# A change to a kernel

A Trainium2 kernel in raw Bass. Each change is traced through the code before it is run; then its result is given, and at the end why.

## The inputs

From the reference program:

~~~python
kernel_name = 'mk_flamingo_gated_d1_seqx_r4_6d3a7f'
~~~

The reference program's inputs, by name, type and shape:

~~~text
x: float32 [16, 128, 256]
ctx_1024: float32 [16, 128, 256]
g_xattn: float32 [1]
g_ffn: float32 [1]
L0_xattn_Wq: float32 [256, 256]
L0_xattn_Wk: float32 [256, 256]
L0_xattn_Wv: float32 [256, 256]
L0_xattn_Wo: float32 [256, 256]
L0_ffn_w1: float32 [1024, 256]
L0_ffn_conv_w: float32 [1024, 1, 3]
L0_ffn_conv_b: float32 [1024]
L0_ffn_w2: float32 [256, 1024]
~~~

## The kernel

This version passes the check below. Parts that the changes do not touch are left out, as marked.

~~~python
from contextlib import ExitStack
import concourse.bass as bass
from concourse import mybir
F32 = mybir.dt.float32
F32R = mybir.dt.float32r
BF16 = mybir.dt.bfloat16
F16 = mybir.dt.float16
ALU = mybir.AluOpType
ACT = mybir.ActivationFunctionType
AX = mybir.AxisListType
P = 128
NB = 16
D = 256
KD = D // P
NH = 16
DH = D // NH
HID = 1024
NC_ = HID // P
# ... lines 19 to 23 left out
SB = 4
# ... lines 25 to 38 left out
TILES = {s: [2 * (s - SB - 2), 2 * (s - SB - 2) + 1] for s in range(SB + 2, NB)}
# ... lines 40 to 42 left out
LAST = NB - SB
FOLDED = (NGRP - 1) * NC_
OPENED = {v: [v + 4] for v in range(LAST - 4)}
OPENED.update({LAST - 3: [LAST, LAST + 1], LAST - 2: [LAST + 2], LAST - 1: [LAST + 3]})
# ... lines 47 to 50 left out
def seq(i):
    return 0 <= i < NB
def build(nc, x, ctxT, wqT, wkT, wvT, woT, w1T, w2T, cwb, gates, out):
    with ExitStack() as stack:
# ... lines 55 to 61 left out
        ones = sb("ones", [P, P])
# ... lines 63 to 69 left out
        wo = sb("wo", [P, KD * D])
        w1f = sb("w1f", [P, KD * HID])
        w2f = sb("w2f", [P, NC_ * D])
        w1q = sb("w1q", [P, KD * HID], BF16)
        w2q = sb("w2q", [P, NC_ * D], F16)
# ... lines 75 to 80 left out
        gate_row = sb("gate_row", [1, 2])
        gate = sb("gate", [P, 2])
        abs_sum = sb("abs_sum", [P, 4])
# ... lines 84 to 117 left out
        xqT = sb("xqT", [P, KD * LAST * P], BF16)
        deq = sb("deq", [P, LAST * P])
# ... lines 120 to 122 left out
        w1r = sb("w1r", [P, KD * HID], F32R)
# ... lines 124 to 126 left out
        y = sb("y", [P, NB * HID])
        z = [y[:, v * HID:(v + 1) * HID] for v in range(NB)]
        zmax = sb("zmax", [P, 4 * NB])
        zdeq = sb("zdeq", [P, NB])
        zq = [sb(f"zq{i}", [P, HID], F16) for i in range(ZQ)]
        zqT = [sb(f"zqT{i}", [P, HID], F16) for i in range(2)]
        ps_max = ps("ps_max", 1024)
        ps_score = ps("ps_score", 1024)
        ps_proj = ps("ps_proj", 1024)
        ps_av = ps("ps_av", 512)
# ... lines 137 to 141 left out
        ps_uT = ps_av
# ... lines 143 to 146 left out
        ps_setup = ps_h[:, 0:4]
# ... lines 148 to 151 left out
        ps_f = ps_av[:, 0:D]
# ... lines 153 to 157 left out
        wk_in, wv_in, wq_in, wo_in = sem("wk_in"), sem("wv_in"), sem("wq_in"), sem("wo_in")
        small_in, gate_in, w1_in, w2_in = (
            sem("small_in"), sem("gate_in"), sem("w1_in"), sem("w2_in"))
        abs_done, gate_ready, sums_ready, gate_done, mean_done, scale_done, deq_done = (
            [sem(f"abs_done{i}") for i in range(2)], sem("gate_ready"), sem("sums_ready"), sem("gate_done"), sem("mean_done"),
            sem("scale_done"), sem("deq_done"))
        wq1_step, wq2_step, w1q_done, w2q_done = sem("wq1_step"), sem("wq2_step"), sem("w1q_done"), sem("w2q_done")
# ... lines 165 to 169 left out
        xT_ready, xT_done, k_ready, v_ready, k_done, v_done, q_ready, q_done = (
            sem("xT_ready"), sem("xT_done"), sem("k_ready"), sem("v_ready"), sem("k_done"), sem("v_done"), sem("q_ready"), sem("q_done"))
        max_ready, max_done, mT_ready, shift_done, score_ready, exp_done = (
            sem("max_ready"), sem("max_done"), sem("mT_ready"), sem("shift_done"), sem("score_ready"), sem("exp_done"))
# ... lines 174 to 180 left out
        total_done, mean1_done, squares_done, ones_done, ident16_done, sh1_done, sh2_done = sem("total_done"), sem("mean1_done"), sem("squares_done"), sem("ones_done"), sem("ident16_done"), sem("sh1_done"), sem("sh2_done")
# ... lines 182 to 189 left out
        def y_tile(T):
            G, c = divmod(T, NC_)
            return y[:, G * SB * HID:(G + 1) * SB * HID].rearrange("p (s c n) -> p c s n", s=SB, c=NC_)[:, c]
        def by_sequence(tile):
            return tile.rearrange("p (s n) -> p s n", n=P)
        def last_half(half, d):
            return half[:, :].rearrange("p (k n) -> p k n", n=GT)[:, :, (d - LAST) * P:(d - LAST + 1) * P]
# ... lines 197 to 207 left out
            return 16 * (i // CB + 1)
        @block.sync
        def _(sp):
            def load_x(i):
                sp.dma_start(xres[:, i * D:(i + 1) * D], x[i * P:(i + 1) * P, :]).then_inc(x_in[i], 16)
            def load_c(i):
                wait(sp, v_ready, i - CB + 1)
                sp.dma_start(cin[i % CB][:, :], ctxT[i * P:(i + 1) * P, :]).then_inc(c_in[i % CB], 16)
            tiled = "(k p) n -> p k n"
            def load_w(dst, src, k, done):
                sp.dma_start(dst[:, :].rearrange("p (k n) -> p k n", k=k), src.rearrange(tiled, p=P)).then_inc(done, 16)
# ... lines 219 to 236 stand in the diff
                load_c(i)
            for v in range(NB):
                sp.wait_ge(res_done, v + 1)
                sp.dma_start(out[v * P:(v + 1) * P, :], xres[:, v * D:(v + 1) * D]).then_inc(stored, 16)
            sp.wait_ge(stored, 16 * NB)
        @block.gpsimd
        def _(gp):
            gp.memset(ident[:, :], 0.0).then_inc(ident_zero, 1)
            gp.memset(minus_half[:, :], -0.5).then_inc(const_done, 1)
            gp.memset(ones16[:, :], 1.0).then_inc(half_const, 1)
# ... lines 247 to 254 left out
            def norm1(i):
                if i < 2:
                    gp.wait_ge(mv1_done, i + 1)
                    gp.tensor_scalar(var1[:, :], mv1[:, 1:2], EPS_LN, None, ALU.add).then_inc(var1_done, 1)
                else:
                    gp.wait_ge(squares_done, i - 1)
                    gp.tensor_scalar(var1[:, :], x_squares[:, :], 1.0 / D, EPS_LN, ALU.mult, ALU.add).then_inc(var1_done, 1)
# ... lines 262 to 271 left out
                gp.tensor_scalar(xn[i % 2][:, :], xres[:, i * D:(i + 1) * D], rstd1[:, :], shift1[:, :],
                                 ALU.mult, ALU.add).then_inc(xn_done, 1)
            def norm2(d):
                gp.wait_ge(mv2_done, d + 1)
                gp.tensor_scalar(var2[:, :], mv2[:, 1:2], EPS_LN, None, ALU.add).then_inc(var2_done, 1)
# ... lines 277 to 282 left out
                gp.tensor_scalar(xn2[:, :], xres[:, d * D:(d + 1) * D], rstd2[:, :], shift2[:, :],
                                 ALU.mult, ALU.add).then_inc(xn2_done, 1)
            def round1(d):
                gp.wait_ge(qrec_done, d + 1)
                wait(gp, xq_ready, d)
                gp.tensor_scalar(xn2[:, :], xn2[:, :], qa[:, 2:3], ROUND, ALU.mult, ALU.add).then_inc(round_done, 1)
                gp.wait_ge(round_done, d + 1)
                if d >= LAST:
                    gp.tensor_scalar(qa[:, 3:4], qa[:, 1:2], w_mean[:, 0:1], None, ALU.mult).then_inc(scaled_step, 1)
                    gp.wait_ge(scaled_step, d - LAST + 1)
                    gp.tensor_scalar(xs[:, :], xn2[:, :], -ROUND, qa[:, 3:4], ALU.add, ALU.mult).then_inc(int_done, 1)
                    return
                gp.tensor_scalar(xq[:, :], xn2[:, :], -ROUND, 1.0, ALU.add, ALU.mult).then_inc(int_done, 1)
# ... lines 296 to 302 left out
            def quantise2(v):
                gp.wait_ge(zs_done, v + 1)
                if 0 <= v - 3 <= len(LATE):
                    gp.wait_ge(conv_done, FIRST_LATE + v + 1)
                wait(gp, zqT_ready, v - ZQ + 1)
                gp.tensor_scalar(zq[v % ZQ][:, :], z[v], zmax[:, 4 * v + 2:4 * v + 3], ROUND16,
                                 ALU.mult, ALU.add).then_inc(zq_done, 1)
                gp.tensor_scalar(zdeq[:, v:v + 1], zmax[:, 4 * v + 1:4 * v + 2], w_deq[:, 0:1], None,
                                 ALU.mult).then_inc(zdeq_done, 1)
            norm1(0)
            norm1(1)
            x_mean(2)
# ... lines 315 to 320 stand in the diff
                if seq(s + 2):
                    norm1(s + 2)
# ... lines 323 to 330 stand in the diff
            round1(NB - 2)
            norm2(NB - 1)
            quantise2(1)
            round1(NB - 1)
            for v in range(2, NB):
                quantise2(v)
        @block.tensor
        def _(pe):
            def keep_busy(count, bank):
                for i in range(count):
                    pe.matmul(bank[:, 0:P], ident[:, :], ident[:, :], start=True, stop=True)
            def x_transpose(n):
                pe.wait_ge(xn_done, n + 1)
                wait(pe, x1_done, n - 2)
                for t in range(KD):
                    mm = pe.transpose(ps_xT[:, t * P:(t + 1) * P], xn[n % 2][:, t * P:(t + 1) * P], ident[:, :])
                mm.then_inc(xT_ready, 1)
            def project_k(n):
                pe.wait_ge(c_in[n % CB], loaded(n))
                if n == 1:
                    pe.wait_ge(k_done, 1)
                else:
                    wait(pe, v_done, n)
                for t in range(KD):
                    for k in range(KD):
                        mm = pe.matmul(ps_k[:, t * P:(t + 1) * P], wk[:, k * D + t * P:k * D + (t + 1) * P],
                                       cin[n % CB][:, k * P:(k + 1) * P], start=(k == 0), stop=(k == KD - 1))
                mm.then_inc(k_ready, 1)
            def project_v(n):
                if n == 0:
                    pe.wait_ge(k_done, 2)
                if n == 1:
                    pe.wait_ge(v_done, 1)
                for k in range(KD):
                    mm = pe.matmul(ps_v, cin[n % CB][:, k * P:(k + 1) * P], wv[:, k * D:(k + 1) * D],
                                   start=(k == 0), stop=(k == KD - 1))
                mm.then_inc(v_ready, 1)
            def project_q(n):
                pe.wait_ge(xT_done, n + 1)
                for t in range(KD):
                    for k in range(KD):
                        mm = pe.matmul(ps_q[:, t * P:(t + 1) * P], wq[:, k * D + t * P:k * D + (t + 1) * P],
                                       xnT[:, k * P:(k + 1) * P], start=(k == 0), stop=(k == KD - 1))
                mm.then_inc(q_ready, 1)
            def max_transpose(b):
                pe.wait_ge(max_done, NP * (b + 1))
                for t in range(KD):
                    mm = pe.transpose(ps_maxT[:, t * P:(t + 1) * P], smax[:, t * P:(t + 1) * P], ident[:, :])
                mm.then_inc(mT_ready, 1)
            def row_stage(b, pair):
                n = b + 1
                if pair == 0:
                    if seq(b):
                        pe.wait_ge(shift_done, b + 1)
                    if seq(n):
                        pe.wait_ge(k_done, n + 1)
                        pe.wait_ge(q_done, n + 1)
                else:
                    if seq(b):
# ... lines 390 to 393 left out
                for j in range(GH):
                    if seq(b):
# ... lines 396 to 403 left out
                    if seq(n) and j % 2 == 0:
# ... lines 405 to 413 left out
            def weigh(a):
                pe.wait_ge(exp_done, NP * (a + 1))
                for j in range(GH):
                    for g in range(NG):
                        h = GH * g + j
                        mm = pe.matmul(ps_av[g * ROW:(g + 1) * ROW, j * P:(j + 1) * P],
                                       V[a % VB][:, h * ROW:(h + 1) * ROW],
                                       prob[g // PG][:, (g % PG * GH + j) * P:(g % PG * GH + j + 1) * P],
                                       start=True, stop=True)
                        if j == GH - 1:
                            mm.then_inc(av_ready, 1)
            def unweighted_transpose(a):
                pe.wait_ge(U_done, a + 1)
                for j in range(GH):
                    mm = pe.transpose(ps_uT[:, j * P:(j + 1) * P], U[:, j * P:(j + 1) * P], ident[:, :])
                mm.then_inc(uT_ready, 1)
            def att_transpose(a):
                pe.wait_ge(att_done, a + 1)
                for t in range(KD):
                    mm = pe.transpose(ps_aT[:, t * P:(t + 1) * P], att[:, t * P:(t + 1) * P], ident[:, :])
                mm.then_inc(aT_ready, 1)
            def project_out(a):
                pe.wait_ge(aT_done, a + 1)
                for t in range(KD):
                    mm = pe.matmul(ps_o, attT[:, t * P:(t + 1) * P], wo[:, t * D:(t + 1) * D],
                                   start=(t == 0), stop=(t == KD - 1))
                mm.then_inc(o_ready, 1)
            def int_transpose(d, tiles_before):
                pe.wait_ge(int_done, d + 1)
                if d >= LAST:
                    pe.wait_ge(v_done, NB)
                    wait(pe, xq_done, 2 * d if d > LAST else 0)
# ... lines 446 to 457 left out
            def w2_column_sums():
                pe.wait_ge(w2q_done, PIECES)
# ... lines 460 to 462 left out
                pe.wait_ge(raw_done, gp_tiles(TILES[SUMS_STEP][0]))
                pe.wait_ge(scaled_dve, dve_tiles(TILES[SUMS_STEP][0]))
                for c in range(NC_):
                    mm = pe.matmul(ps_w2sum, ones16[:, :], w2q[:, c * D:(c + 1) * D],
                                   start=(c == 0), stop=(c == NC_ - 1))
                mm.then_inc(sum2_ready, 1)
            def hidden(T, ints_before):
                G, c = divmod(T, NC_)
                if T >= FOLDED:
# ... lines 472 to 476 left out
                    for k in range(KD):
                        for half in (xsT_hi, xsT_lo):
                            mm = pe.matmul(late_bank(T)[:, :], w1r[:, k * HID + c * P:k * HID + (c + 1) * P],
                                           half[:, k * GT:(k + 1) * GT],
                                           start=(k == 0 and half is xsT_hi), stop=(k == KD - 1 and half is xsT_lo))
# ... lines 482 to 485 left out
                         gp_tiles(T) if on_gp(T - 1) else dve_tiles(T))
                else:
                    pe.wait_ge(xq_done, 2 * min(ints_before, LAST))
                    if T >= TILES[NB - 1][0]:
                        pe.wait_ge(scaled_dve, dve_tiles(T))
                for k in range(KD):
                    mm = pe.matmul(ps_h[:, :], w1q[:, k * HID + c * P:k * HID + (c + 1) * P],
                                   xqT[:, k * LAST * P + G * GT:k * LAST * P + (G + 1) * GT],
                                   start=(k == 0), stop=(k == KD - 1))
                mm.then_inc(h_ready, 1)
# ... lines 496 to 543 stand in the diff
                    pe.wait_ge(max_done, NP * NB)
                if v == 1:
                    pe.wait_ge(exp_done, NP * NB)
                pe.wait_ge(conv_done, NC_ * (v // SB + 1))
                wait(pe, z_done, v - 1)
                for c in range(NC_):
                    mm = pe.transpose(ps_z[v % 2][:, c * P:(c + 1) * P],
                                      y[:, v * HID + c * P:v * HID + (c + 1) * P], ident[:, :])
                mm.then_inc(zT_ready, 1)
            pe.wait_ge(ident_done, 1)
            keep_busy(WARM, ps_av)
# ... lines 555 to 560 stand in the diff
            project_k(1)
            row_stage(-1, 0)
            row_stage(-1, 1)
            x_transpose(1)
            keep_busy(2, ps_av)
            pe.wait_ge(wv_in, 16)
            project_v(0)
            project_q(1)
            max_transpose(0)
# ... lines 570 to 582 stand in the diff
                if i == 1:
                    pe.wait_ge(xq_done, 2 * 2)
                for half in range(2):
                    mm = pe.matmul(ps_setup[:, 2 + i:3 + i], ones[:, :], abs_sum[:, 2 * half + i:2 * half + i + 1],
                                   start=(half == 0), stop=(half == 1))
                mm.then_inc(sums_ready, 1)
            step(2, lambda: weight_mean(0))
            pe.wait_ge(mean_done, 1)
            pe.wait_ge(ident16_done, 1)
            step(3)
            step(4, lambda: weight_mean(1))
            pe.wait_ge(mean_done, 2)
            step(5)
            pe.wait_ge(w1q_done, PIECES)
            for s in range(SB + 2, NB - 1):
                step(s)
# ... lines 599 to 606 left out
                for c in range(NC_):
                    mm = pe.transpose(ps_zq.bitcast(F16)[:, c * P:(c + 1) * P],
                                      zq[v % ZQ][:, c * P:(c + 1) * P], ident_h[:, :])
                mm.then_inc(zqT_ready, 1)
            def project_down(v):
                if v == 0:
                    pe.wait_ge(att_done, NB)
                wait(pe, res_done, v)
                pe.wait_ge(zqT_done, v + 1)
                for c in range(NC_):
# ... lines 617 to 626 stand in the diff
            hidden(21, LAST)
            pe.wait_ge(x1_done, NB - 1)
            keep_busy(3, ps_xT)
            att_transpose(NB - 1)
            pe.wait_ge(att_done, NB)
            keep_busy(2, ps_av)
            project_out(NB - 1)
            keep_busy(3, ps_av)
            hidden(22, LAST)
            y_transpose(3)
            int_transpose(NB - 2, 23)
            keep_busy(12, ps_av)
            hidden(23, LAST)
            zq_transpose(0)
            keep_busy(2, ps_av)
            project_down(0)
            int_transpose(NB - 1, 24)
            for v in range(NB):
# ... lines 645 to 648 left out
                if v in LATE:
                    hidden(LATE[v], NB)
                for u in OPENED.get(v, ()):
                    y_transpose(u)
        @block.scalar
        def _(act):
            def sum_x(i):
                act.wait_ge(x_in[i], 16)
                wait(act, mean1_done, i - 2)
                act.activation(unused[0][:, :], xres[:, i * D:(i + 1) * D], ACT.Identity,
                               accum_out=x_total[:, :]).then_inc(total_done, 1)
            def square_x(i):
                act.wait_ge(mean1_done, i - 1)
                wait(act, var1_done, i)
                act.activation(unused[1][:, :], xres[:, i * D:(i + 1) * D], ACT.Square, bias=minus_mean[:, :],
                               accum_out=x_squares[:, :]).then_inc(squares_done, 1)
            def x_copy(n):
                act.wait_ge(xT_ready, n + 1)
                wait(act, q_ready, n)
                act.activation(xnT[:, :], ps_xT, ACT.Copy).then_inc(xT_done, 1)
            def k_copy(n):
                act.wait_ge(k_ready, n + 1)
                wait(act, score_ready, PG * NP * (n - KB + 1))
                for e in range(2):
                    ac = act.activation(KT[n % KB][:, :].rearrange("p (t e k) -> p t e k", t=KD, e=2)[:, :, e, :],
                                        ps_k.rearrange("p (t k) -> p t k", t=KD), ACT.Identity,
                                        bias=shift_row[:, e:e + 1], scale=head_mask[:, e:e + 1])
                ac.then_inc(k_done, 1)
            def v_copy(n):
                act.wait_ge(v_ready, n + 1)
                wait(act, av_ready, NG * (n - VB + 1))
                act.activation(V[n % VB][:, :].rearrange("p (h w) -> p h w", w=ROW)[:, :, 0:DH],
                               ps_v.rearrange("p (h w) -> p h w", w=DH), ACT.Copy).then_inc(v_done, 1)
            def q_copy(n):
                act.wait_ge(q_ready, n + 1)
                wait(act, shift_done, n - 1)
                act.activation(QT[n % 2][:, :], ps_q, ACT.Copy).then_inc(q_done, 1)
            def exponent(b, pair):
                act.wait_ge(score_ready, PG * (NP * b + pair + 1))
                wait(act, av_ready, NG * b)
                act.activation(prob[pair][:, :], ps_score[:, :], ACT.Exp, scale=DH ** -0.5).then_inc(exp_done, 1)
            def u_copy(a):
                act.wait_ge(av_ready, NG * (a + 1))
                wait(act, uT_ready, a)
                act.activation(U[:, :], ps_av[:, :], ACT.Copy).then_inc(U_done, 1)
            def att_copy(a):
                act.wait_ge(aT_ready, a + 1)
                wait(act, o_ready, a)
                act.activation(attT[:, :], ps_aT, ACT.Copy).then_inc(aT_done, 1)
            def int_copy(d):
                act.wait_ge(xq_ready, d + 1)
                if d >= LAST:
                    act.activation(last_half(xsT_hi, d), ps_xsT.rearrange("p (k n) -> p k n", n=P),
                                   ACT.Copy).then_inc(hi_done, 1)
                    return
                act.activation(xqT[:, :].rearrange("p (k n) -> p k n", n=LAST * P)[:, :, d * P:(d + 1) * P],
                               ps_xqT.rearrange("p (k n) -> p k n", n=P), ACT.Copy).then_inc(xq_done, 1)
                act.activation(deq[:, d * P:(d + 1) * P], ps_deq, ACT.Identity,
                               scale=w_mean[:, 0:1]).then_inc(xq_done, 1)
# ... lines 708 to 711 left out
            def middle_tap(T):
                c = T % NC_
                if T >= FOLDED:
                    act.wait_ge(h_ready, T + 1)
                    act.activation(y_tile(T), by_sequence(late_bank(T)[:, :]), ACT.Identity,
                                   bias=conv[:, 4 * c + 3:4 * c + 4],
                                   scale=conv[:, 4 * c + 1:4 * c + 2]).then_inc(tap1_done, 1)
                    return
                if on_gp(T):
                    act.wait_ge(scaled_gp, gp_tiles(T) + 1)
                else:
                    act.wait_ge(scaled_dve, dve_tiles(T) + 1)
                act.activation(y_tile(T), by_sequence(hid[T % HB][:, :]), ACT.Identity,
                               bias=conv[:, 4 * c + 3:4 * c + 4],
                               scale=conv[:, 4 * c + 1:4 * c + 2]).then_inc(tap1_done, 1)
            def w2_sums_copy():
                act.wait_ge(sum2_ready, 1)
                act.activation(w2sum[:, :], ps_w2sum, ACT.Copy).then_inc(sum2_done, 1)
# ... lines 730 to 752 stand in the diff
                    raw_copy(T)
# ... lines 754 to 776 stand in the diff
            act.wait_ge(mask_done, 1)
            act.wait_ge(v_ones, VB)
# ... lines 779 to 784 stand in the diff
            v_copy(0)
            q_copy(1)
            v_copy(1)
# ... lines 788 to 799 stand in the diff
                    act.wait_ge(w1q_done, PIECES)
# ... lines 801 to 813 stand in the diff
            for s in range(SB + 3, NB - 1):
                step(s)
            last_step()
            def silu(v):
                act.wait_ge(zT_ready, v + 1)
                act.activation(z[v], ps_z[v % 2][:, :], ACT.Silu).then_inc(z_done, 1)
            def quantised_copy(v):
                act.wait_ge(zqT_ready, v + 1)
                wait(act, f_ready, v - 1)
                act.activation(zqT[v % 2][:, :].bitcast(F32), ps_zq, ACT.Copy).then_inc(zqT_done, 1)
            act.activation(scratch[:, :], ones[:, 0:1], ACT.Silu)
            act.wait_ge(w2q_done, PIECES)
            u_copy(NB - 1)
            silu(0)
            middle_tap(19)
            int_copy(NB - 3)
            silu(1)
            middle_tap(20)
            att_copy(NB - 1)
            silu(2)
            middle_tap(21)
            int_copy(NB - 2)
            silu(3)
            middle_tap(22)
            quantised_copy(0)
            int_copy(NB - 1)
            middle_tap(23)
            for v in range(NB):
                if v + 1 < NB:
                    quantised_copy(v + 1)
                if v in LATE:
                    middle_tap(LATE[v])
                for u in OPENED.get(v, ()):
                    silu(u)
        @block.vector
        def _(dve):
# ... lines 850 to 858 left out
            def row_max(n, pair):
                dve.wait_ge(max_ready, PG * (NP * n + 2 - pair))
                dst = smax[:, :].rearrange("p (t g e d) -> p g t e d", t=KD, g=NG, e=2)[:, pair * PG:(pair + 1) * PG, :, :, 0]
                dve.tensor_reduce(dst, first_max(n, pair)[:, :].rearrange("p (g t e k) -> p g t e k", g=PG, t=KD, e=2),
                                  AX.X, ALU.max).then_inc(max_done, 1)
            def shift_q(b):
                dve.wait_ge(mT_ready, b + 1)
                dve.wait_ge(q_done, b + 1)
                for e in range(2):
                    tt = dve.scalar_tensor_tensor(
                        Qs[:, :].rearrange("p (t e q) -> p t e q", t=KD, e=2)[:, :, e, :],
                        ps_maxT.rearrange("p (t q) -> p t q", t=KD), max_row[:, e:e + 1],
                        QT[b % 2][:, :].rearrange("p (t q) -> p t q", t=KD), ALU.mult, ALU.add)
                tt.then_inc(shift_done, 1)
            def normalise(a):
                av = ps_uT[:, :].rearrange("p (h w) -> p h w", w=ROW)
                dve.wait_ge(uT_ready, a + 1)
                dve.reciprocal(rden[:, :].unsqueeze(2), av[:, :, DH:DH + 1]).then_inc(rden_done, 1)
                dve.wait_ge(rden_done, a + 1)
                dve.tensor_tensor(att[:, :].rearrange("p (h w) -> p h w", w=DH), av[:, :, 0:DH],
                                  rden[:, :].unsqueeze(2).broadcast_to([P, NH, DH]), ALU.mult).then_inc(att_done, 1)
            def residual1(a):
                dve.wait_ge(o_ready, a + 1)
                dve.scalar_tensor_tensor(at(a), ps_o, gate[:, 0:1], at(a), ALU.mult, ALU.add).then_inc(x1_done, 1)
                dve.wait_ge(x1_done, a + 1)
                wait(dve, mv2_done, a)
                dve.bn_stats(stats2[:, :], at(a)).then_inc(st2_done, 1)
                dve.wait_ge(st2_done, a + 1)
                wait(dve, xn2_done, a)
                dve.bn_aggr(mv2[:, :], stats2[:, :]).then_inc(mv2_done, 1)
            def quantise1(d):
                dve.wait_ge(xn2_done, d + 1)
                dve.tensor_reduce(qa[:, 0:1], xn2[:, :], AX.X, ALU.max,
                                  apply_absolute_value=True).then_inc(amax_done, 1)
                dve.wait_ge(amax_done, d + 1)
                wait(dve, xq_ready, d)
                dve.tensor_scalar(qa[:, 1:2], qa[:, 0:1], EPS_Q, 1.0 / QMAX, ALU.max, ALU.mult).then_inc(qstep_done, 1)
                dve.wait_ge(qstep_done, d + 1)
                dve.reciprocal(qa[:, 2:3], qa[:, 1:2]).then_inc(qrec_done, 1)
# ... lines 898 to 904 left out
            def outer_taps(T):
# ... lines 906 to 908 left out
                dve.scalar_tensor_tensor(y3[:, :, 1:P], h3[:, :, 0:P - 1], conv[:, 4 * c:4 * c + 1], y3[:, :, 1:P],
                                         ALU.mult, ALU.add).then_inc(tap0_done, 1)
                dve.wait_ge(tap0_done, T + 1)
                dve.scalar_tensor_tensor(y3[:, :, 0:P - 1], h3[:, :, 1:P], conv[:, 4 * c + 2:4 * c + 3],
                                         y3[:, :, 0:P - 1], ALU.mult, ALU.add).then_inc(conv_done, 1)
            def ternary(k, wf, wt, i, step_done, done):
                n = KD * HID // PIECES
                wf, wt = wf[:, k * n:(k + 1) * n], wt[:, k * n:(k + 1) * n]
                dve.wait_ge(scale_done, i + 1)
                dve.tensor_scalar(wf, wf, w_scale[:, i:i + 1], 1.0, ALU.mult, ALU.min).then_inc(step_done, 1)
                dve.wait_ge(step_done, 2 * k + 1)
                dve.tensor_scalar(wf, wf, -1.0, ROUND, ALU.max, ALU.add).then_inc(step_done, 1)
                dve.wait_ge(step_done, 2 * k + 2)
                dve.tensor_scalar(wt, wf, ROUND, None, ALU.subtract).then_inc(done, 1)
            def remainder(d):
                dve.wait_ge(hi_done, d - LAST + 1)
                dve.tensor_tensor(last_half(xsT_lo, d), ps_xsT.rearrange("p (k n) -> p k n", n=P),
                                  last_half(xsT_hi, d), ALU.subtract).then_inc(xq_done, 2)
# ... lines 927 to 963 stand in the diff
            for e in range(2):
                dve.tensor_reduce(head_mask[:, e:e + 1], halves[:, 1 - e], AX.XY, ALU.add)
                dve.tensor_reduce(shift_row[:, e:e + 1], halves[:, e, :, 0], AX.X, ALU.add, negate=True)
                first = dve.tensor_reduce(max_row[:, e:e + 1], halves[:, e, :, 0], AX.X, ALU.add)
            first.then_inc(mask_done, 1)
            for i in range(VB):
                dve.memset(V[i][:, :].rearrange("p (h w) -> p h w", w=ROW)[:, :, DH + 1:ROW], 0.0)
                dve.memset(V[i][:, :].rearrange("p (h w) -> p h w", w=ROW)[:, :, DH:DH + 1], 1.0).then_inc(v_ones, 1)
            norm_stats1(0)
            dve.memset(smax[:, :], 0.0).then_inc(max_zero, 1)
            dve.memset(ones[:, :], 1.0).then_inc(ones_done, 1)
            norm_stats1(1)
            dve.tensor_copy(ident16[:, :], ident[:, :]).then_inc(ident16_done, 1)
            dve.tensor_copy(ident_h[:, :], ident[:, :]).then_inc(ident_h_done, 1)
# ... lines 978 to 985 stand in the diff
                                  ALU.mult, ALU.max).then_inc(mean_done, 1)
                dve.wait_ge(mean_done, i + 1)
# ... lines 988 to 1005 stand in the diff
            def token_scale(v):
                m = zmax[:, 4 * v:4 * v + 4]
                dve.wait_ge(z_done, v + 1)
                dve.tensor_reduce(m[:, 0:1], z[v], AX.X, ALU.max,
                                  apply_absolute_value=True).then_inc(zmax_step, 1)
                dve.wait_ge(zmax_step, 2 * v + 1)
                dve.tensor_scalar(m[:, 1:2], m[:, 0:1], EPS_Q, 1.0 / QMAX, ALU.max, ALU.mult).then_inc(zmax_step, 1)
                dve.wait_ge(zmax_step, 2 * v + 2)
                dve.reciprocal(m[:, 2:3], m[:, 1:2]).then_inc(zs_done, 1)
            def residual2(v):
                dve.wait_ge(f_ready, v + 1)
# ... lines 1017 to 1023 stand in the diff
            outer_taps(19)
            quantise1(NB - 2)
            dequantise(21)
            remainder(NB - 3)
            residual1(NB - 1)
            outer_taps(20)
            token_scale(1)
            dequantise(22)
            quantise1(NB - 1)
            remainder(NB - 2)
# ... lines 1034 to 1037 left out
            remainder(NB - 1)
            for v in range(NB):
                if v + 3 < LAST:
                    token_scale(v + 3)
                if LAST <= v + 2 < NB:
# ... lines 1043 to 1046 left out
def kernel(x, ctx_1024, g_xattn, g_ffn, L0_xattn_Wq, L0_xattn_Wk, L0_xattn_Wv, L0_xattn_Wo,
# ... lines 1048 to 1056 left out
    arrays = {
# ... lines 1058 to 1062 left out
        "woT": heads(np.asarray(L0_xattn_Wo).T, 0, 2, 1),
# ... lines 1064 to 1066 left out
        "gates": np.concatenate([np.asarray(g_xattn), np.asarray(g_ffn)]).reshape(1, 2),
# ... lines 1068 to 1075 left out
~~~

## The check

Each version is built for the chip and then run in the instruction-level simulator with its race detector on. The run must end, and the outputs must be finite and agree with the reference within bounds. A version can fail by a data race, a semaphore race, a deadlock, NaN or inf, wrong values, a read of memory that it has not written, or a refusal by the build. The simulator fills memory that was never written with NaN and refuses most reads of bytes that still belong to an earlier tile. The race detector takes semaphore waits and drains, with what follows from them, as order. Queue order serves between TensorE's matmuls and transposes, except in the row-tile case below; on another engine it does not order a compute instruction's write after an earlier compute instruction's read, whatever the distance. It also counts as data races, when nothing orders them, two engines on one PSUM bank and 32-partition quadrant, reads included; two matmuls from different row tiles of one tiling mode into one bank and quadrant; and two Pool instructions in which different Q7 cores both read or both write the same 16 partitions, the cores being counted from each operand's start partition. A wait on an engine's compute instruction covers its earlier compute instructions. Most reads of SBUF or PSUM bytes last written under another tensor's name are refused, padding included.

## Change 1, to the kernel above

~~~diff
--- before.py
+++ after.py
@@ -219,18 +219,18 @@
             load_c(0)
             load_w(wk, wkT, KD, wk_in)
             load_x(0)
+            sp.dma_start(gate_row[:, :], gates).then_inc(gate_in, 16)
             load_w(wv, wvT, KD, wv_in)
             load_w(wq, wqT, KD, wq_in)
             load_x(1)
             load_c(1)
-            sp.dma_start(gate_row[:, :], gates).then_inc(gate_in, 16)
             load_x(2)
             load_c(2)
+            load_w(wo, woT, KD, wo_in)
             load_w(w1f, w1T, KD, w1_in)
             load_x(3)
             load_c(3)
             load_w(w2f, w2T, NC_, w2_in)
-            load_w(wo, woT, KD, wo_in)
             sp.dma_start(conv[:, :], cwb).then_inc(small_in, 16)
             for i in range(4, NB):
                 load_x(i)
@@ -315,6 +315,7 @@
             for s in range(NB):
                 if seq(s - 2):
                     norm2(s - 2)
+                    round1(s - 2)
                 for T in TILES.get(s, ()):
                     if on_gp(T):
                         dequantise(T)
@@ -323,8 +324,6 @@
                 if seq(s + 3):
                     gp.wait_ge(sh1_done, s + 3)
                     x_mean(s + 3)
-                if seq(s - 2):
-                    round1(s - 2)
             gp.wait_ge(deq_done, 1)
             norm2(NB - 2)
             quantise2(0)
@@ -496,48 +495,47 @@
             def step(s, between=lambda: None):
                 b, n, a, d = s, s + 1, s - 1, s - 2
                 tiles = TILES.get(s, ())
-                if seq(d):
-                    project_out(d)
-                if seq(n):
+                if s == 1:
+                    project_v(n)
+                else:
                     project_k(n)
-                    x_transpose(n)
-                if seq(a):
-                    weigh(a)
-                max_transpose(b)
+                x_transpose(n)
                 if s == SUMS_STEP:
                     w2_column_sums()
                 elif seq(d - 1):
                     int_transpose(d - 1, min(tiles, default=0))
-                if seq(n):
-                    project_q(n)
+                weigh(a)
+                max_transpose(b)
                 if s == SUMS_STEP:
                     int_transpose(d - 1, min(tiles))
-                if seq(a):
-                    unweighted_transpose(a)
+                project_q(n)
+                unweighted_transpose(a)
                 between()
                 for T in tiles[0:1]:
                     hidden(T, s - 2)
                 row_stage(b, 0)
                 for T in tiles[1:2]:
                     hidden(T, s - 2)
-                if seq(a):
-                    att_transpose(a)
-                if seq(n):
+                att_transpose(a)
+                if s > 1:
                     project_v(n)
+                project_out(a)
                 row_stage(b, 1)
             def last_step():
                 b, a, d = NB - 1, NB - 2, NB - 3
                 T, U_ = TILES[b]
-                project_out(d)
                 hidden(T, LAST)
+                int_transpose(d - 1, T)
+                keep_busy(4, ps_av)
                 weigh(a)
                 max_transpose(b)
-                int_transpose(d - 1, T)
                 unweighted_transpose(a)
                 row_stage(b, 0)
                 y_transpose(0)
                 hidden(U_, LAST)
                 att_transpose(a)
+                keep_busy(3, ps_av)
+                project_out(a)
                 row_stage(b, 1)
             def y_transpose(v):
                 if v == 0:
@@ -555,6 +553,9 @@
             pe.wait_ge(wk_in, 16)
             project_k(0)
             x_transpose(0)
+            pe.wait_ge(gate_in, 16)
+            pe.wait_ge(ones_done, 1)
+            pe.matmul(ps_setup[:, 0:2], ones[0:1, :], gate_row[:, :], start=True, stop=True).then_inc(gate_ready, 1)
             keep_busy(3, ps_av)
             pe.wait_ge(wq_in, 16)
             project_q(0)
@@ -570,13 +571,11 @@
             pe.wait_ge(v_ones, VB)
             project_v(1)
             row_stage(0, 0)
-            keep_busy(10, ps_av)
+            project_k(2)
+            keep_busy(2, ps_av)
             row_stage(0, 1)
-            pe.wait_ge(gate_in, 16)
-            pe.wait_ge(ones_done, 1)
-            pe.matmul(ps_setup[:, 0:2], ones[0:1, :], gate_row[:, :], start=True, stop=True).then_inc(gate_ready, 1)
+            pe.wait_ge(wo_in, 16)
             step(1)
-            pe.wait_ge(wo_in, 16)
             def weight_mean(i):
                 pe.wait_ge(gate_done, 1)
                 pe.wait_ge(abs_done[i], 2)
@@ -617,10 +616,10 @@
                     pe.matmul(ps_f, zqT[v % 2][:, c * P:(c + 1) * P], w2q[:, c * D:(c + 1) * D],
                               start=(c == 0), stop=False)
                 pe.matmul(ps_f, shift16[:, :], w2sum[:, :], start=False, stop=True).then_inc(f_ready, 1)
-            project_out(NB - 2)
+            hidden(20, LAST)
             int_transpose(NB - 3, 20)
+            keep_busy(4, ps_av)
             weigh(NB - 1)
-            hidden(20, LAST)
             y_transpose(1)
             unweighted_transpose(NB - 1)
             y_transpose(2)
@@ -730,23 +729,18 @@
             def step(s, extra=lambda: None):
                 b, n, a, d = s, s + 1, s - 1, s - 2
                 tiles = TILES.get(s, ())
-                last = TILES.get(s - 1, ())
-                if seq(a):
-                    exponent(a, 1)
-                extra()
-                for T in last[1:2]:
-                    middle_tap(T)
-                if seq(n):
+                exponent(a, 1)
+                if s > 1:
                     k_copy(n)
-                    x_copy(n)
-                if seq(a):
-                    u_copy(a)
+                x_copy(n)
+                u_copy(a)
+                if s == 1:
+                    v_copy(n)
                 if s == SUMS_STEP:
                     w2_sums_copy()
                 if seq(d - 1):
                     int_copy(d - 1)
-                if seq(n):
-                    q_copy(n)
+                q_copy(n)
                 if seq(n + 1):
                     square_x(n + 1)
                 for T in tiles[0:1]:
@@ -754,23 +748,24 @@
                 if seq(n + 2):
                     sum_x(n + 2)
                 exponent(b, 0)
-                if seq(a):
-                    att_copy(a)
+                att_copy(a)
                 for T in tiles[0:1]:
                     middle_tap(T)
-                if seq(n):
+                if s > 1:
                     v_copy(n)
+                for T in tiles[1:2]:
+                    middle_tap(T)
+                extra()
             def last_step():
                 b, a, d = NB - 1, NB - 2, NB - 3
-                before, now = TILES[b - 1], TILES[b]
+                now = TILES[b]
                 exponent(a, 1)
                 raw_copy(now[0])
+                int_copy(d - 1)
                 u_copy(a)
-                middle_tap(before[1])
-                int_copy(d - 1)
                 exponent(b, 0)
+                att_copy(a)
                 middle_tap(now[0])
-                att_copy(a)
                 exponent(b, 1)
             act.wait_ge(const_done, 1)
             act.activation(scratch[:, :], minus_half[:, :], ACT.Exp)
@@ -779,6 +774,8 @@
             x_copy(0)
             k_copy(0)
             q_copy(0)
+            act.wait_ge(gate_ready, 1)
+            act.activation(gate[:, :], ps_setup[:, 0:2], ACT.Tanh).then_inc(gate_done, 1)
             k_copy(1)
             sum_x(2)
             x_copy(1)
@@ -788,12 +785,12 @@
             square_x(2)
             sum_x(3)
             exponent(0, 0)
-            def weight_sum(i, k):
-                w, loaded_w = ((w1f, w1_in), (w2f, w2_in))[i]
+            k_copy(2)
+            def weight_sum(k):
                 def half():
-                    act.wait_ge(loaded_w, 16)
-                    act.activation(y[:, (2 * i + k) * HID:(2 * i + k + 1) * HID], w[:, k * HID:(k + 1) * HID], ACT.Abs,
-                                   accum_out=abs_sum[:, 2 * k + i:2 * k + i + 1]).then_inc(abs_done[i], 1)
+                    act.wait_ge(w2_in, 16)
+                    act.activation(y[:, k * HID:(k + 1) * HID], w2f[:, k * HID:(k + 1) * HID], ACT.Abs,
+                                   accum_out=abs_sum[:, 2 * k + 1:2 * k + 2]).then_inc(abs_done[1], 1)
                 return half
             def first_weights(k):
                 def half():
@@ -801,13 +798,11 @@
                     act.activation(w1r[:, k * HID:(k + 1) * HID], w1q[:, k * HID:(k + 1) * HID],
                                    ACT.Copy).then_inc(w1r_done, 1)
                 return half
-            step(1, weight_sum(0, 0))
-            act.wait_ge(gate_ready, 1)
-            act.activation(gate[:, :], ps_setup[:, 0:2], ACT.Tanh).then_inc(gate_done, 1)
-            step(2, weight_sum(0, 1))
+            step(1)
+            step(2, weight_sum(0))
             act.wait_ge(mean_done, 1)
-            step(3, weight_sum(1, 0))
-            step(4, weight_sum(1, 1))
+            step(3, weight_sum(1))
+            step(4)
             step(5, first_weights(0))
             act.wait_ge(small_in, 16)
             step(6, first_weights(1))
@@ -927,37 +922,36 @@
             def step(s, extra=lambda k: None):
                 b, n, a, d = s, s + 1, s - 1, s - 2
                 tiles, last = TILES.get(s, ()), TILES.get(s - 1, ())
-                if seq(b):
-                    row_max(b, 0)
-                if seq(d):
-                    residual1(d)
+                row_max(b, 0)
                 for T in last[0:1]:
                     outer_taps(T)
                 extra(0)
                 shift_q(b)
+                if seq(d):
+                    quantise1(d)
+                if seq(a):
+                    normalise(a)
                 for T in last[1:2]:
                     outer_taps(T)
-                if seq(a):
-                    normalise(a)
                 if seq(n):
                     row_max(n, 1)
-                if seq(d):
-                    quantise1(d)
                 for T in tiles[1:2]:
                     dequantise(T)
                 extra(1)
+                if seq(a):
+                    residual1(a)
             def last_step():
                 b, a, d = NB - 1, NB - 2, NB - 3
                 before, now = TILES[b - 1], TILES[b]
                 row_max(b, 0)
-                residual1(d)
                 outer_taps(before[0])
                 shift_q(b)
+                quantise1(d)
+                normalise(a)
                 outer_taps(before[1])
-                normalise(a)
-                quantise1(d)
+                remainder(d - 1)
                 dequantise(now[1])
-                remainder(d - 1)
+                residual1(a)
                 outer_taps(now[0])
             dve.wait_ge(ident_done, 1)
             halves = ident[:, :].rearrange("p (g e d) -> p e g d", e=2, d=DH)
@@ -978,8 +972,13 @@
             dve.wait_ge(max_zero, 1)
             row_max(0, 1)
             step(0)
-            step(1)
             dve.wait_ge(gate_done, 1)
+            def first_sums(k):
+                if k == 0:
+                    dve.wait_ge(w1_in, 16)
+                dve.tensor_reduce(abs_sum[:, 2 * k:2 * k + 1], w1f[:, k * HID:(k + 1) * HID], AX.X, ALU.add,
+                                  apply_absolute_value=True).then_inc(abs_done[0], 1)
+            step(1, first_sums)
             def weight_scale(i):
                 dve.wait_ge(sums_ready, i + 1)
                 dve.tensor_scalar(w_mean[:, i:i + 1], ps_setup[:, 2 + i:3 + i], 1.0 / (HID * D), EPS_Q,
@@ -988,18 +987,31 @@
                 dve.reciprocal(w_scale[:, i:i + 1], w_mean[:, i:i + 1]).then_inc(scale_done, 1)
                 if i == 1:
                     dve.tensor_scalar(w_deq[:, 0:1], w_mean[:, 1:2], gate[:, 1:2], None, ALU.mult).then_inc(deq_done, 1)
-            def pieces(first, *weight, scale=None):
-                def part(k):
-                    ternary(first + k, *weight)
-                    if scale is not None and k == 1:
-                        weight_scale(scale)
-                return part
-            step(2, lambda k: weight_scale(0) if k == 1 else None)
-            step(3, pieces(0, w1f, w1q, 0, wq1_step, w1q_done))
-            step(4, pieces(2, w1f, w1q, 0, wq1_step, w1q_done, scale=1))
-            step(5, pieces(0, w2f, w2q, 1, wq2_step, w2q_done))
+            w1_args = (w1f, w1q, 0, wq1_step, w1q_done)
+            w2_args = (w2f, w2q, 1, wq2_step, w2q_done)
+            def second(k):
+                if k == 1:
+                    weight_scale(0)
+                    ternary(0, *w1_args)
+            def third(k):
+                ternary(1 + k, *w1_args)
+            def fourth(k):
+                if k == 0:
+                    ternary(3, *w1_args)
+                else:
+                    weight_scale(1)
+                    ternary(0, *w2_args)
+            def fifth(k):
+                ternary(1 + k, *w2_args)
+            def sixth(k):
+                if k == 0:
+                    ternary(3, *w2_args)
+            step(2, second)
+            step(3, third)
+            step(4, fourth)
+            step(5, fifth)
             dve.wait_ge(small_in, 16)
-            step(6, pieces(2, w2f, w2q, 1, wq2_step, w2q_done))
+            step(6, sixth)
             for s in range(SB + 3, NB - 1):
                 step(s)
             last_step()
@@ -1017,7 +1029,6 @@
                 dve.wait_ge(zdeq_done, v + 1)
                 dve.scalar_tensor_tensor(at(v), ps_f, zdeq[:, v:v + 1], at(v),
                                          ALU.mult, ALU.add).then_inc(res_done, 1)
-            residual1(NB - 2)
             dequantise(20)
             token_scale(0)
             normalise(NB - 1)
~~~

### Trace

1. Hunks, in order.
 - SP: `gate_row` moves up and `wo` moves ahead of `w1f` (gate_in, wo_in).
 - GpSimd: `round1(s - 2)` follows `norm2(s - 2)` (xn2, qa, xq/xs).
 - PE `step`: for s == 1 it does `project_v(n)` first and no `project_k`. Except at `SUMS_STEP`, `int_transpose` precedes `weigh`. `project_out(a)` replaces `project_out(d)` and sits near the end.
 - PE `last_step`: int_transpose earlier, two keep_busy on ps_av, project_out(a) added.
 - PE prologue: gate matmul earlier, `project_k(2)` between the row stages, wo_in wait before step(1).
 - PE tail: project_out(NB-2) gone, hidden(20) first, one keep_busy.
 - ACT `step`: k_copy only for s > 1, v_copy early for s == 1, middle_tap of the second tile and extra at the end; last_step reordered.
 - ACT prologue: Tanh after q_copy(0), `k_copy(2)` after `exponent(0, 0)`; only w2 absolute sums remain.
 - DVE: residual1(a) at the end of the step, quantise1 before normalise, w1 absolute sums through tensor_reduce, ternary pieces redistributed.

2. Gate path. The matmul reads `ones[0:1, :]` after `ones_done` and `gate_row` after `gate_in`. DVE writes `ones` right after norm_stats1(0), which needs nothing from this matmul. ACT reads ps_setup after `gate_ready`, and the next writer shown in that bank, weight_mean, waits `gate_done`. DVE waits gate_done before step(1), where residual1(0) first reads `gate`. Ordered.

3. wo and w1f. PE waits `wo_in` before step(1), whose project_out(0) is the first reader of wo. DVE `first_sums(0)` waits `w1_in` 16 before reading w1f, and abs_sum columns 0 and 2 are both written. On SP, w1f stands behind load_c(2), which needs v_ready 3 - CB, supplied by projections issued before project_k(2). No cycle.

4. Absolute sums. abs_done[0] reaches 2 in DVE step 1 and abs_done[1] reaches 2 at the ends of ACT steps 2 and 3, in time for weight_mean in PE steps 2 and 4. ACT writes columns 1 and 3. Together with DVE's columns 0 and 2, all four are covered.

5. Ternary pieces. w1: 0 in step 2, 1 and 2 in step 3, 3 in step 4. w2: 0 in step 4, 1 and 2 in step 5, 3 in step 6. The step counts 2k+1 and 2k+2 follow that order. weight_scale(0) precedes w1 piece 0, and weight_scale(1) precedes w2 piece 0. PE waits w1q_done before step 6, and w2q is complete at extra(0) of step 6, before shift_q(6). Counts agree.

6. Does GpSimd's earlier round1 form a cycle? At s = 2, round1(0) waits qrec_done 1 from DVE quantise1(0), after shift_q(2). That needs PE max_transpose(2), and PE step 2 needs xn for row 3, made in GP step 1. norm1(4) behind round1(0) serves PE step 3. Middle, s = 9: round1(7) needs PE step 9, which uses int_done 7 from GP step 8. Last, s = 15: round1(13) needs shift_q(15), which does not need dequantise(18). No cycle appears.

7. project_out(a) and its readers. Step s ends with project_out(s-1), and `wait(pe, x1_done, n - 2)` in step s+1 asks for s, thus residual1(s-1). DVE does it at the end of its step s. At the write, row_stage(b, 0) has already waited k_done, q_done and shift_done. Whether ps_o shares the bank of ps_v cannot be seen, since its definition is left out. The wait in x_transpose guards ps_xT against ps_o, which suggests another bank than ps_v.

8. The keep_busy writes into ps_av. In last_step, normalise(NB-3) has been waited by att_transpose(NB-3). After att_transpose(NB-2) the bank is again free of readers. In the tail the same wait still holds. Clean on the printed lines.

9. last_step, s = 15. int_transpose(12) waits int_done 13 and v_done 16; v_copy(15) is in ACT step 14. ACT int_copy(12) stands after raw_copy(18), and hidden(18) is issued before int_transpose(12). residual1(14) needs project_out(14), then att_copy(14) after exponent(15, 0), then row_stage(15, 0); none needs residual1(14). No cycle.

10. The hoisted K projection and early V projection. PE issues `row_stage(0, 0)`, `project_k(2)`, keep_busy, `row_stage(0, 1)`, the wo_in wait, then step(1), which begins with `project_v(2)`. project_k(2) waits v_done 2, so v_copy(1) is finished. It then increments k_ready to 3, on which ACT's `k_copy(2)` reads ps_k. What makes project_v(2) wait for that read? Its body has waits only for n == 0 (`k_done, 2`) and n == 1 (`v_done, 1`); for n = 2 it has none.

11. Does ps_v share a bank with ps_k? `project_v(0)` waits k_done 2 although its operands, cin and wv, do not come from k_copy. `project_k` waits v_done n although it writes only ps_k. Both waits make sense only if the two outputs conflict, by bank or by columns. The aliases are left out, but this is strong. For n ≥ 2 the old order put project_v(n) after row_stage(b, 0), whose `pe.wait_ge(k_done, n + 1)` gave k_done 3 for n = 2. The new code keeps that for s > 1: in step 9, row_stage(9, 0) waits k_done 11 before project_v(10). In step 1, row_stage(1, 0) comes after project_v(2).

12. Could an intervening wait cover it? row_stage(0, 0) waited only k_done 2. The waits of row_stage(0, 1) are partly left out. A wait on exp_done 1 for reusing ps_score would cover `exponent(0, 0)`, but k_copy(2) stands after it on ACT. If KB is 2, k_copy(2) itself waits score_ready for all of row 0, thus for row_stage(0, 1), so it runs just when project_v(2) starts. The wo_in wait is a DMA with no link to ACT. keep_busy has no waits. weigh(0), which waits exponent(0, 1) behind k_copy(2), comes after project_v(2). So an ACT read and a PE write meet unordered. The Trainium skill's PSUM page says a TensorE write and a ScalarE read on one bank and quadrant collide even at disjoint columns.

13. Weighing. The one open fault is project_v(2) writing the bank of ps_k while k_copy(2) reads it, with k_done 3 not waited until row_stage(1, 0). It depends on the inferred shared bank and on unseen waits in row_stage(0, 1). No deadlock, missing data or illegal operand was found elsewhere. The forecast is a data race in step(1), reported as a PSUM conflict between PE and ACT.

Verdict before the run: it fails with a data race (chance of passing: 21 in 100).

### Result

The version failed with a data race.

~~~text
PsumBankConflict: PSUM bank conflict (core 0): Activation READ(ps_proj) and the earlier PE WRITE(ps_proj) both use PSUM bank 4, partitions 0-31, and nothing orders them: the earlier instruction is PE instruction #82 and engine Activation is only synchronized with PE instructions through #80.
Prior Instruction I-794 :  PE Matmult out=[dt.float32@ps_proj_set+256:[[1024, 128], [1, 256]]] in=[dt.float32@wv_set+256:[[512, 128], [1, 256]], dt.float32@cin2_set+128:[[256, 128], [1, 128]]] start_tensor_calc=False stop_tensor_calc=True tile_size=(128, 128) tile_position=(0, 0)  update:S[v_ready]++1
Current Instruction I-2763 : ACT Activation wait:S[score_ready]>=4 out=[dt.float32@KT0_set:[[512, 128], [256, 2], [1, 128]]] in=[dt.float32@ps_proj_set:[[1024, 128], [1, 256]], dt.float32@shift_row_set:[[2, 128], [1, 1]], dt.float32@head_mask_set:[[2, 128], [1, 1]], 0] func=ActivationFunctionType.Identity 
~~~

## Trying a fix

Steps 10 to 12 found it. PE #82 is a matmul of project_v(2), writing bank 4 at ps_proj+256; the ACT instruction is k_copy(2), reading ps_k with score_ready at 4. The repair must make that projection wait for k_done 3.

~~~diff
--- before.py
+++ after.py
@@ -361,4 +361,6 @@
                 if n == 1:
                     pe.wait_ge(v_done, 1)
+                if n == 2:
+                    pe.wait_ge(k_done, 3)
                 for k in range(KD):
                     mm = pe.matmul(ps_v, cin[n % CB][:, k * P:(k + 1) * P], wv[:, k * D:(k + 1) * D],
~~~

k_copy(2) gives the third k_done, so the value projection starts only after ps_k has been read. The copy needs project_k(2) and score_ready 4, likely complete with row_stage(0, 1); both precede the new wait on PE, so no cycle appears. Rows from 3 on keep row_stage's k_done wait. The remaining risk is a second conflict over unseen PSUM aliases among the moved transposes and output projections. Chance of passing: 77 in 100.

The patched version passed the check.

The pass shows that the check finds no bank conflict and no deadlock in this version. It was not run on a chip. The patch cures the fault: `k_done` 3 comes from `k_copy(2)` itself. It gives up the overlap of `project_v(2)` with that copy and keeps every line of the change. The wait could also stand in `step`, before `project_v(n)` under `if s == 1:`.

## Why change 1 failed

The check decides the case: two engines on one PSUM bank and quadrant need an order, even at disjoint columns. Before the change, `pe.wait_ge(k_done, n + 1)` in `row_stage(1, 0)` stood ahead of the V projection and protected the pair.

The Trainium skill's PSUM page reports a TensorE write against a ScalarE read on one bank and quadrant as `PSUM_COLLISION`, with mostly wrong read data, so an overlap could corrupt K.

The trace in hindsight. Steps 10 to 12 decided it, with the right cause. Step 11 inferred the shared bank and step 12 supposed that KB might be 2; both rested on left-out lines, and the message confirms both.

Step 12's "row_stage(0, 0) waited only k_done 2" is right about the count of `k_done`, but incomplete as a list of waits: the stage also waits `shift_done` 1 and `q_done` 2; neither covers `k_copy(2)`. Step 2's "right after norm_stats1(0)" is false: the `smax` memset stands between. Step 3's "supplied by projections" is likely false: `cin2` shows that CB is at least 3, so 3 - CB is at most 0.

Step 7's "Step s ends with project_out(s-1)" is false: `row_stage(b, 1)` follows it, which does not touch the argument about `x1_done`. Step 7's bank doubt about ps_o rested on left-out aliases; the patched version's pass shows no conflict there in the simulator.

To carry over. When a PSUM access is moved ahead of a wait, check that some chain of waits still orders it against every access of another engine to the same bank and quadrant, even where the columns are disjoint.
